# A change to a kernel

A Trainium2 kernel in raw Bass. Each change is traced through the code before it is run; then its result is given, and at the end why.

## The inputs

From the reference program:

~~~python
kernel_name = 'mk_macaron_d4_jaxref_r8_82cc13'
~~~

The reference program's inputs, by name, type and shape:

~~~text
L0_attn_x: float32 [2, 512, 256]
L0_attn_q_w: float32 [256, 256]
L0_attn_k_w: float32 [256, 256]
L0_attn_v_w: float32 [256, 256]
L0_attn_g_w: float32 [256, 256]
L0_attn_out_w: float32 [256, 256]
L0_attn_fc1_w: float32 [256, 1024]
L0_attn_fc1_b: float32 [1024]
L0_attn_fc2_w: float32 [1024, 256]
L0_attn_fc2_b: float32 [256]
L0_attn_retn_norm_w: float32 [256]
L0_attn_final_norm_w: float32 [256]
L0_ffn_wg_router: float32 [32, 256]
L0_ffn_w_gate: float32 [32, 256, 176]
L0_ffn_w_up: float32 [32, 256, 176]
L0_ffn_w_down: float32 [32, 176, 256]
L0_ffn_ws_gate: float32 [256, 352]
L0_ffn_ws_up: float32 [256, 352]
L0_ffn_ws_down: float32 [352, 256]
L1_attn_Wq: float32 [256, 256]
L1_attn_bq: float32 [256]
L1_attn_Wk: float32 [256, 256]
L1_attn_bk: float32 [256]
L1_attn_Wv: float32 [256, 256]
L1_attn_bv: float32 [256]
L1_attn_Wo: float32 [256, 256]
L1_attn_bo: float32 [256]
L1_attn_Wi: float32 [256, 1]
L1_attn_bi: float32 [1]
L1_ffn_weight: float32 [256, 256]
L1_ffn_bias: float32 [256]
L2_attn_W_in: float32 [256, 1288]
L2_attn_conv_w: float32 [768, 4]
L2_attn_conv_b: float32 [768]
L2_attn_dt_bias: float32 [8]
L2_attn_A_log: float32 [8]
L2_attn_D_param: float32 [8]
L2_attn_norm_w: float32 [512]
L2_attn_W_out: float32 [512, 256]
L2_ffn_wg: float32 [256, 8]
L2_ffn_W: float32 [8, 256, 256]
L2_ffn_b: float32 [8, 256]
L3_attn_in_proj_w: float32 [256, 8512]
L3_attn_conv_w: float32 [4352, 4]
L3_attn_conv_b: float32 [4352]
L3_attn_dt_bias: float32 [64]
L3_attn_A_log: float32 [64]
L3_attn_D_param: float32 [64]
L3_attn_norm_w: float32 [4096]
L3_attn_out_proj_w: float32 [4096, 256]
L3_ffn_gate_w: float32 [8, 256]
L3_ffn_w1: float32 [8, 256, 176]
L3_ffn_w2: float32 [8, 176, 256]
L3_ffn_w3: float32 [8, 256, 176]
L3_ffn_sw1: float32 [256, 176]
L3_ffn_sw2: float32 [176, 256]
L3_ffn_sw3: float32 [256, 176]
~~~

## The kernel

This version passes the check below. Parts that the changes do not touch are left out, as marked.

~~~python
from contextlib import ExitStack, nullcontext
from itertools import chain
import concourse.bass as bass
from concourse import mybir
ALU = mybir.AluOpType
ACT = mybir.ActivationFunctionType
F32 = mybir.dt.float32
F32R = mybir.dt.float32r
BF16 = mybir.dt.bfloat16
U32 = mybir.dt.uint32
AX = mybir.AxisListType.X
STAGES = ["moe0", "ret", "moe0", "bin", "attn", "bin", "moe2", "ssd2", "moe2", "moe3", "ssd3", "moe3"]
EPS = 1e-5
NT = 8
WP, GU = 1248, 736
CAP = 384
HALF = 4
MAIN = 256
# ... lines 19 to 22 left out
        self.sem, self.n, self.at = sem, 0, {}
# ... lines 24 to 33 left out
class Engine:
    def __init__(self, done, sure=False, e=None):
        self.e, self.done, self.last, self.seen, self.sure = e or Dry(), done, None, {}, sure
    def wait_ge(self, signal, *label):
        value = signal.at[label] if label and self.sure else signal.at.get(label, 0) if label else signal.n
        if value > self.seen.get(signal, 0):
            self.seen[signal] = value
            self.e.wait_ge(signal.sem, value)
    def then_inc(self, signal, *label, by=1):
        signal.n += by
        if label:
            signal.at[label] = signal.n
        if self.last is not None:
            self.last.then_inc(signal.sem, by)
        return self
    def frees(self, bank):
        bank.readers.append((self.done, self.done.n))
        return self
    def mark(self, *label):
        self.done.at[label] = self.done.n
    def mm(self, o, l, r, start, stop):
        self.last = self.e.matmul(o, l, r, start=start, stop=stop, skip_group_check=True)
        return self
    def tr(self, o, a, ident):
        self.last = self.e.transpose(o, a, ident)
        return self
    def act(self, o, a, f, **kw):
        self.last = self.e.activation(o, a, f, **kw)
        return self
    def tt(self, o, a, b, op):
        self.last = self.e.tensor_tensor(o, a, b, op)
        return self
    def ts(self, o, a, s1, op0, s2=None, op1=None, **kw):
        self.last = self.e.tensor_scalar(o, a, s1, s2, op0, **(dict(kw, op1=op1) if op1 is not None else kw))
        return self
    def stt(self, o, a, s, b, op0, op1, **kw):
        self.last = self.e.scalar_tensor_tensor(out=o, in0=a, scalar=s, in1=b, op0=op0, op1=op1, **kw)
        return self
    def red(self, o, a, op):
        self.last = self.e.tensor_reduce(o, a, AX, op)
        return self
    def rcp(self, o, a):
        self.last = self.e.reciprocal(o, a)
        return self
    def copy(self, o, a):
        self.last = self.e.tensor_copy(o, a)
        return self
    def bn(self, o, a):
        self.last = self.e.bn_stats(o, a)
        return self
    def bn_end(self, o, a):
        self.last = self.e.bn_aggr(o, a)
        return self
    def top8(self, o, a):
        self.last = self.e.max(o, a)
        return self
    def replace(self, o, found, a, x):
        self.last = self.e.match_replace(o, found, a, x)
        return self
    def ttr(self, **kw):
        self.last = self.e.tensor_tensor_reduce(**kw)
        return self
    def memset(self, o, x):
        self.last = self.e.memset(o, x)
        return self
    def dma(self, o, i):
        self.last = self.e.dma_start(o, i)
        return self
    def gather(self, out, out_off, in_, in_off):
        def at(ap):
            return None if ap is None else bass.IndirectOffsetOnAxis(ap=ap, axis=0)
        self.last = self.e.indirect_dma_start(out=out, out_offset=at(out_off), in_=in_, in_offset=at(in_off))
# ... lines 106 to 114 left out
    def take(self, pe, *key):
        k = len(self.order)
        b = Bank(k, self.aps[k % 8])
        self.order.append(b)
        self.uses[key] = b
        if k >= 8 and len(self.old) > k:
            assert self.old[k - 8].readers
            for signal, value in self.old[k - 8].readers:
                if value > pe.seen.get(signal, 0):
                    pe.seen[signal] = value
                    pe.e.wait_ge(signal.sem, value)
        return b.ap
    def of(self, *key):
        return self.uses[key]
# ... lines 129 to 138 left out
def cols(t):
    return slice(t * 128, (t + 1) * 128)
def build(nc, D, out):
    ctx = ExitStack()
    with ctx:
        def sb(name, shape, dt=F32):
            return ctx.enter_context(nc.sbuf_tensor(name, shape, dt))
# ... lines 146 to 149 left out
        PE, V, A, G = (sig(n) for n in ("pe_done", "dve_done", "act_done", "pool_done"))
        banks = [ctx.enter_context(nc.psum_tensor(f"ps{i}", [128, 512], F32)) for i in range(8)]
        ps = Psum([b[:, :] for b in banks])
        X = sb("X", [128, NT, 256])
        cst = sb("cst", [128, 5, 128])
        ident, tri, stri, iota, stl = (cst[:, i, :] for i in range(5))
        ones = sb("ones", [128, 128])
        triB = sb("triB", [128, 2, 128], BF16)
        striB, onesB = triB[:, 0, :], triB[:, 1, :]
        pidx = sb("pidx", [128, 1])
        epsc = sb("epsc", [128, 1])
        lst = sb("lst", [128, NT, 6])
        lmv = sb("lmv", [128, NT, 2])
        lrs = sb("lrs", [128, 2, NT])
        NWORK, NWT = 13768, 25328
        views = {}
        def region(name, n, cut=None):
            with ExitStack() as over:
                views[name] = [(lo, hi, over.enter_context(nc.sbuf_tensor(f"{name}_r{lo}", [128, hi - lo], F32R)))
                               for lo, hi in ([(0, cut), (cut, n)] if cut else [(0, n)])]
            return sb(name, [128, n])[:, :]
        ering = region("ering", 5 * WP).rearrange("p (a b) -> p a b", a=5)
        work = region("work", NWORK)
        CUT = 17296
        wt = region("wt", NWT, CUT)
        H = region("H", NT * 256).rearrange("p (t d) -> p t d", t=NT)
        hT = region("hT", 2048).rearrange("p (c n) -> p c n", c=2)
        top = {"work": 0, "wt": 0}
# ... lines 178 to 182 left out
        def carve(region, shape):
            n = 1
            for s in shape:
                n *= s
            t, size = (work, NWORK) if region == "work" else (wt, NWT)
            o = top[region]
            top[region] = o + n
            assert top[region] <= size, (region, top[region])
            return shaped(t[:, o:o + n], shape)
        def W(*shape):
            return carve("work", shape)
        def rnd(a):
            for lo, hi, t in views[a.tensor.name]:
                if lo <= a.offset < hi:
                    ap = [list(x) for x in a.ap]
                    assert a.offset + sum((n - 1) * abs(st) for st, n in ap[1:]) < hi
                    ap[0][0] = hi - lo
                    return bass.AP(tensor=t, offset=a.offset - lo, ap=ap)
        def f32(a):
            return rnd(a).bitcast(F32)
        def mm3(pe, o, l, r, start, stop):
            l, r = [rnd(x) for x in l], [rnd(x) for x in r]
            pe.mm(o, l[0], r[0], start, False)
            pe.mm(o, l[0], r[1], False, False)
            return pe.mm(o, l[1], r[0], False, stop)
# ... lines 208 to 211 left out
        def bc(ap, shape):
            return ap.to_broadcast(shape)
        wts, wdma = {}, {}
        def weights(key, names):
            wdma[key] = sig("w_" + key)
            todo = []
            for n, shape, bcast in names:
                wts[n] = carve("wt", shape)
                todo.append((wts[n], D[n].partition_broadcast(128) if bcast else D[n]))
            return todo
# ... lines 222 to 232 stand in the diff
                                       ("ret_Gx", (4, 68), 0), ("ret_nw", (2,), 0), ("ret_fw", (2,), 0),
                                       ("ret_fc1b", (8,), 0), ("ret_fc2b", (256,), 1)])
        wload["bin"] = weights("bin", [("bin_w", (2, 256), 0), ("bin_b", (256,), 1)])
        wload["attn"] = weights("attn", [("attn_wq", (2, 512), 0), ("attn_wk", (2, 512), 0), ("attn_wv", (2, 256), 0),
                                         ("attn_wo", (4, 256), 0), ("attn_bq", (4,), 0), ("attn_bk", (4,), 0),
                                         ("attn_wi", (2,), 0), ("attn_bi", (1,), 1), ("attn_bv", (256,), 1),
                                         ("attn_bo", (256,), 1)])
        top["wt"] = max(top["wt"], CUT)
        early_end = top["wt"]
        wload["moe2"] = weights("moe2", [("moe2_wr", (2, 8), 0), ("moe2_w", (8, 2, 256), 0), ("moe2_b", (256,), 0)])
        wload["ssd2"] = ssd_weights("ssd2", 512, 8, [("ssd2_wg", (3072,), 0)])
        def load_weights(sp, key):
            for a, src in wload[key]:
                sp.dma(a, src).then_inc(wdma[key], "all", by=16)
        s_cst, s_x, s_ecap = sig("cst_in"), sig("x_in"), sig("ecap_in")
        s_out = sig("x_out")
# ... lines 249 to 256 stand in the diff
            return A if t % 2 == 0 else V
        def need_hT(pe, si, tiles):
            for t in tiles:
                pe.wait_ge(hT_by(t), "hT", si, t)
# ... lines 261 to 461 left out
        def routing_scratch():
            r, at = Box(), [0]
# ... lines 464 to 684 left out
        for si in (0, 2):
# ... lines 686 to 792 left out
        flat = sgs.rearrange("p a b -> p (a b)")
# ... lines 794 to 1037 left out
        M1.R, M1.t1 = W(4, 4, 17), W(4, 4, 17)
# ... lines 1039 to 1377 left out
        M4.col, M4.cge, M4.cgt, M4.eqb, M4.msk, M4.pre, M4.pos = (W(2, 4) for _ in range(7))
# ... lines 1379 to 1384 left out
        flat = [ering[:, j, i * 512:(i + 1) * 512] for j in range(5) for i in range(2)]
# ... lines 1386 to 1466 left out
        def a_attn(a, si):
# ... lines 1468 to 1477 left out
            for s in order[si]:
                a_step(a, s)
                t = s[-1]
                if s[0] == "scores":
                    mx, dn, rc = m_.mx[t % 4], m_.dn[t % 4], m_.rc[t % 4]
                    for r in range(4):
# ... lines 1484 to 1489 left out
                        for m in range(4):
                            h = 4 * r + m
                            a.act(p[:, m, :], b.ap[:, cols(m)], ACT.Exp, scale=0.25, bias=mx[:, h:h + 1],
                                  accum_out=dn[:, h:h + 1]).then_inc(A)
# ... lines 1494 to 1511 left out
        def v_attn(v, si):
# ... lines 1513 to 1533 left out
            msk, pre = m_.msk, m_.pre
# ... lines 1535 to 1843 left out
        def g_moe3(g, si):
# ... lines 1845 to 1847 left out
            for e in range(9):
                w = ering[:, e % 4, :]
                g.wait_ge(A, "w", si, e)
                g.tt(rnd(w), w, f32(M5.wh[e % 3]), ALU.subtract).then_inc(G, "w", si, e)
        def sp_expert3(sp, si, e):
            sp.dma(ering[:, e % 4, :], D["moe3_w"][e]).then_inc(esem[e % 4], si, e, by=16)
        def sp_moe3(sp, si):
# ... lines 1855 to 1858 left out
            for s in order[si]:
# ... lines 1860 to 1919 stand in the diff
            q = SSD[STAGES[si]]
            todo, begun = [], set()
            def front(j):
# ... lines 1923 to 1959 left out
            while units or live:
# ... lines 1961 to 1980 left out
                if units:
                    u = unit(*units.pop(0))
# ... lines 1983 to 1990 stand in the diff
            return slice(b * 512, b * 512 + 512)
        def state_of(j, c4):
            return 3 * j + c4
# ... lines 1994 to 2043 left out
        def a_conv(a, si, q, done, key, ci, o):
            b = ps.of(*key)
            a.wait_ge(done, *key)
            a.act(o, b.ap, ACT.Identity, scale=wts[q.key + "_cw"][:, ci, 3:4], bias=wts[q.key + "_cb"][:, ci:ci + 1])
            a.then_inc(A, "conv", *key)
        def v_conv(v, si, q, key, ci, o):
            b = ps.of(*key)
            v.wait_ge(A, "conv", *key)
            for s in (1, 2, 3):
                v.stt(o[:, s:512], b.ap[:, 0:512 - s], wts[q.key + "_cw"][:, ci, 3 - s:4 - s], o[:, s:512], ALU.mult, ALU.add)
                v.then_inc(V, "conv", *key)
                if s < 3:
                    v.wait_ge(V)
            v.frees(b)
        def pe_front(pe, si, q, j, seg):
# ... lines 2059 to 2063 left out
            wx, wz = q.xz[g % 2][:, :, 0:512], q.xz[g % 2][:, :, 512:1024]
            for i in {0: (0,), 1: (1,), 2: (2,), 3: (3,)}.get(seg, ()):
                b = ps.take(pe, "xq", si, j, i)
                pe.wait_ge(V, "x_split", si, g)
                for t in range(4 * b_, 4 * b_ + 4):
                    pe.wait_ge(V, "hl", si, t)
                for c in range(2):
                    mm3(pe, b, (q.xhi[:, c, cols(i)], wx[:, c, cols(i)]),
                        (H[:, 4 * b_:4 * b_ + 4, cols(c)], hT[:, c, half_cols(b_)]), c == 0, c == 1)
# ... lines 2073 to 2087 stand in the diff
            last = b_ == 1 and g + 1 < q.ng
            if seg == 2:
                four = q.dA[:, 4 * b_:4 * b_ + 4, g * 8:g * 8 + 8]
                a.wait_ge(V, "dA", si)
# ... lines 2092 to 2094 left out
                a.then_inc(A, "dA4", si, j)
            elif seg == 3:
                b, sc = ps.of("cumT", si, j), wts["scan_c"]
                if j:
                    a.wait_ge(V, "L", si, j - 1)
                a.wait_ge(PE, "cumT", si, j)
                a.act(rnd(q.hi), b.ap[:, 0:128], ACT.Copy).then_inc(A)
                a.act(q.ca, b.ap[:, 0:128], ACT.Identity, scale=sc[:, 0:1], bias=sc[:, 1:2]).then_inc(A)
# ... lines 2103 to 2134 stand in the diff
                wo, hi, nw = q.out[g % 2], q.wohi[g % 2], wts[q.key + "_nw"]
                if q.key == "ssd3":
                    a.wait_ge(s_wo[g % 2], "in", g)
                if g >= 2:
                    a.wait_ge(PE, "wo", si, 8 * (g - 2) + 7)
                for i in range(4):
                    a.act(rnd(hi[:, i, :]), wo[:, i, :], ACT.Copy, scale=nw[:, g * 4 + i:g * 4 + i + 1])
                    a.then_inc(A, "o_split", si, g)
        def a_split_x(a, si, q, g):
# ... lines 2144 to 2156 stand in the diff
            v.wait_ge(A, name, si, g)
            v.tt(rnd(w), w, f32(q.xhi if name == "x_split" else q.zhi), ALU.subtract).then_inc(V, name, si, g)
        def v_front(v, si, q, j, seg):
# ... lines 2160 to 2184 stand in the diff
                    v.stt(rnd(wo[:, i, :]), wo[:, i, :], nw[:, g * 4 + i:g * 4 + i + 1], f32(hi[:, i, :]), ALU.mult, ALU.subtract)
                    v.then_inc(V, "o_split", si, g)
        def pe_unit(pe, si, q, j, c4, seg):
            (g, b_), n = q.jobs[j], 4 * j + c4
# ... lines 2189 to 2204 stand in the diff
                    pe.wait_ge(A, "Btok", si, b_)
                    pe.mm(b, q.Btok[:, b_, c4, :], q.xw[state_of(j, c4) % 2], True, True).then_inc(PE, "S", si, n)
                b = ps.take(pe, "y", si, n)
# ... lines 2208 to 2229 stand in the diff
                if n >= 2:
                    a.wait_ge(PE, "y", si, n - 2)
# ... lines 2232 to 2267 stand in the diff
                if c4 < 3:
                    b, m = ps.of("S", si, n), state_of(j, c4)
                    new = q.st[m % 2]
                    if m >= 2:
                        v.wait_ge(PE, "off", si, unit_of(m - 2) + 1)
                    if c4 == 0:
                        v.wait_ge(PE, "S", si, n)
                        v.copy(new, b.ap).then_inc(V, "S", si, n).frees(b)
# ... lines 2276 to 2283 left out
                    v.tt(y, y, b.ap, ALU.add).then_inc(V, "y2", si, n).frees(b)
                else:
# ... lines 2286 to 2299 stand in the diff
                if g == 0:
                    v.copy(q.yacc[:, t, :], b.ap[:, 0:256]).then_inc(V, "yacc", si, t).frees(b)
                else:
# ... lines 2303 to 2311 stand in the diff
                v.wait_ge(V)
                v.stt(X[:, t, :], q.yacc[:, t, :], q.rs[:, 2, t:t + 1], X[:, t, :], ALU.mult, ALU.add).then_inc(V, "X", si, t)
        def g_unit(g_, si, q, j, c4, seg):
            (g, b_), n, t = q.jobs[j], 4 * j + c4, 4 * q.jobs[j][1] + c4
            heads = slice(g * 8, g * 8 + 8)
            if seg == 1:
                x = v8(q.xt[j % 2][:, c4, :])
                g_.wait_ge(A, "xt", si, j, c4)
                if n >= 2:
                    g_.wait_ge(PE, "y", si, n - 2)
                g_.tt(v8(q.xq[n % 2]), x, bc(q.dt[:, t, heads].unsqueeze(2), [128, 8, 64]), ALU.mult).then_inc(G, "xq", si, n)
                if c4 < 3:
                    m = state_of(j, c4)
# ... lines 2325 to 2334 stand in the diff
                g_.wait_ge(V, "S", si, n - 1)
# ... lines 2336 to 2346 stand in the diff
            e.wait_ge(A, "wd", si)
            e.wait_ge(V, "wd", si)
# ... lines 2349 to 2373 left out
        def a_ssd(a, si):
            q = SSD[STAGES[si]]
            for s in order[si]:
# ... lines 2377 to 2379 left out
                elif s[0] == "z_split":
                    a_split_z(a, si, q, s[1])
                elif s[0] == "softplus":
# ... lines 2383 to 2397 stand in the diff
                elif s[0] == "ready":
# ... lines 2399 to 2405 left out
        def v_ssd(v, si):
            q = SSD[STAGES[si]]
            for s in order[si]:
                v_step(v, s)
# ... lines 2410 to 2417 stand in the diff
                         bc(wts[q.key + "_dtb"].unsqueeze(1), [128, NT, q.nh]), ALU.add).then_inc(V, "dtr", si).frees(b)
                elif s[0] == "dA":
                    v.wait_ge(A, "ln", si)
                    v.stt(q.dt, q.dtr, 0.0, q.cum, ALU.max, ALU.add).then_inc(V)
                    v.wait_ge(V)
                    v.stt(q.dA, q.dt, -1.0, bc(q.nA.unsqueeze(1), [128, NT, q.nh]), ALU.mult, ALU.mult).then_inc(V, "dA", si)
                elif s[0] == "cum":
# ... lines 2425 to 2430 left out
                    v.tt(q.wd, q.wd, q.dt, ALU.mult).then_inc(V, "wd", si)
# ... lines 2432 to 2437 left out
                elif s[0] == "unit":
# ... lines 2439 to 2446 stand in the diff
                elif s[0] == "front":
# ... lines 2448 to 2456 stand in the diff
        def sp_ssd(sp, si):
            q = SSD[STAGES[si]]
            if q.key == "ssd2":
# ... lines 2460 to 2474 stand in the diff
                        sp.wait_ge(PE, "wo", si, 4 * s[1] + 3)
# ... lines 2476 to 2486 left out
        def tensor(pe):
# ... lines 2488 to 2494 left out
            for si, name in enumerate(STAGES):
                enter(pe, si)
                run[name](pe, si)
                pe.mark("end", si)
        def vector(v):
# ... lines 2500 to 2506 stand in the diff
                v_step(v, s)
            v.mark("end", -1)
# ... lines 2509 to 2526 left out
        def gpsimd(g):
# ... lines 2528 to 2534 left out
            for si, name in enumerate(STAGES):
                enter(g, si)
                run[name](g, si)
                g.mark("end", si)
        def sync(sp):
# ... lines 2540 to 2546 stand in the diff
            sp.wait_ge(V, "zero")
            for i in range(NJ):
                sp.dma(slot_rows(xe, i), zeros).then_inc(s_fill, "in", by=16)
            sp.dma(slot_rows(ye, NJ), zeros).then_inc(s_yfill, "in", by=16)
# ... lines 2551 to 2587 left out
def tables():
# ... lines 2589 to 2591 left out
    c["cst"] = np.stack([np.eye(128), p[:, None] <= p[None, :], p[:, None] < p[None, :],
                         np.broadcast_to(p[None, :], (128, 128)),
                         p[:, None] > p[None, :]], 1).astype(np.float32)
    own = (np.arange(8)[None, :, None] * 128 + p[:, None, None]) * 32 + np.arange(32)
# ... lines 2596 to 2606 stand in the diff
    ang = np.repeat(1.0 / 10000.0 ** np.linspace(0.0, 1.0, 8), 2).astype(np.float32)
# ... lines 2608 to 2623 left out
    G = np.zeros((128, 4, 4))
# ... lines 2625 to 2629 left out
def layout(I):
    import numpy as np
    o = dict(tables())
    def rows(w):
        k = w.shape[0] // 128
        return w.reshape(k, 128, -1).transpose(1, 0, 2)
    def cols(v):
        return v.reshape(-1, 128).T
# ... lines 2638 to 2682 left out
    for key, pre, di, nh, wi, wo in (("ssd2", "L2_attn_", 512, 8, "W_in", "W_out"),
                                     ("ssd3", "L3_attn_", 4096, 64, "in_proj_w", "out_proj_w")):
        w = rows(I[pre + wi])
        ng = nh // 8
        gs = []
        wout = rows(I[pre + wo])
        for g in range(ng):
            xz = np.concatenate([w[:, :, di + 512 * g:di + 512 * g + 512], w[:, :, 512 * g:512 * g + 512]], 2)
# ... lines 2691 to 2693 left out
        o[key + "_wdt"] = w[:, :, 2 * di + 256:]
# ... lines 2695 to 2701 stand in the diff
    import concourse.bacc as bacc
# ... lines 2703 to 2705 left out
    D = {n: nc.dram_tensor("in_" + n, a.shape, mybir.dt.from_np(a.dtype), kind="ExternalInput").ap()
# ... lines 2707 to 2711 left out
~~~

## The check

Each version is built for the chip and then run in the instruction-level simulator with its race detector on. The run must end, and the outputs must be finite and agree with the reference within bounds. A version can fail by a data race, a semaphore race, a deadlock, NaN or inf, wrong values, a read of memory that it has not written, or a refusal by the build. The simulator fills memory that was never written with NaN and refuses most reads of bytes that still belong to an earlier tile.

## Change 1, to the kernel above

~~~diff
--- before.py
+++ after.py
@@ -222,11 +222,11 @@
         def ssd_weights(key, di, nh, wg):
             return weights(key, [(key + "_wdt", (2, nh), 0), (key + "_wbc", (2, 256), 0), (key + "_cw", (di // 128 + 2, 4), 0),
                                  (key + "_cb", (di // 128 + 2,), 0), (key + "_nw", (di // 128,), 0),
-                                 (key + "_dtb", (nh,), 1), (key + "_Al", (nh,), 1), (key + "_D", (nh,), 1)] + wg)
+                                 (key + "_dtb", (nh,), 1), (key + "_Al", (nh,), 1), (key + "_D", (di // 128,), 0)] + wg)
         wload = {}
         wload["moe0"] = weights("moe0", [("moe0_wr", (2, 32), 0)])
         wload["moe3"] = weights("moe3", [("moe3_wr", (2, 8), 0)])
-        wload["ssd3"] = ssd_weights("ssd3", 4096, 64, [("scan_c", (14,), 0)])
+        wload["ssd3"] = ssd_weights("ssd3", 4096, 64, [("scan_c", (28,), 0)])
         mark = top["wt"]
         wload["ret"] = weights("ret", [("ret_wqkvg", (2, 1024), 0), ("ret_ow", (2, 256), 0), ("ret_fc1", (2, 1024), 0),
                                        ("ret_fc2", (8, 256), 0), ("ret_cos", (4, 512), 0), ("ret_sin", (4, 512), 0),
@@ -249,8 +249,9 @@
         get, wk = sb("get", [128, NT, 6], U32), sb("wk", [128, NT, 6])
         xe = nc.dram_tensor("xe", (ROWS, 256), F32).ap()
         ye = nc.dram_tensor("ye", (SLOTS, 256), F32).ap()
-        ecap, zero = sb("ecap", [128, 288]), sb("zero", [128, 256])
-        zeros = bc(zero[:, :].unsqueeze(1), [128, 32, 256])
+        early = sb("early", [128, 544])[:, :]
+        ecap, zero = early[:, 0:288], early[:, 288:544]
+        zeros = bc(zero.unsqueeze(1), [128, 32, 256])
         most, over = sb("most", [128, 1])[:, :], sb("over", [128, 1], U32)[:, :]
         joined = nc.dram_tensor("joined", (1, 1), F32).ap()
         def hT_by(t):
@@ -1860,60 +1861,55 @@
                 if s[0] == "next" and s[1] + 4 < 9:
                     sp.wait_ge(PE, "down", si, s[1], 3)
                     sp_expert3(sp, si, s[1] + 4)
+        def fl(a):
+            return a.rearrange("p t h -> p (t h)")
         def ssd_buffers(key, di, nh):
             q = Box()
             ng = nh // 8
-            top["work"], top["wt"] = 0, mark
-            room = [[ering[:, i, :], 0] for i in range(5)]
-            limit = NWT if key == "ssd3" else early_end
+            flat = ering.rearrange("p a b -> p (a b)")
+            room = [[flat, 0, 5 * WP], [work, 0, NWORK], [wt, mark, CUT], [wt, CUT, NWT if key == "ssd3" else early_end], [early, 0, 544]]
             def pick(*shape):
                 n = 1
                 for x in shape:
                     n *= x
                 for r in room:
-                    if r[1] + n <= WP:
+                    if r[1] + n <= r[2]:
                         r[1] += n
                         return shaped(r[0][:, r[1] - n:r[1]], shape)
-                o = top["wt"]
-                if o + n <= limit and not o < CUT < o + n:
-                    return carve("wt", shape)
-                if top["work"] + n <= NWORK:
-                    return carve("work", shape)
-                top["wt"] = max(o, CUT)
-                return carve("wt", shape)
+                raise ValueError((key, shape, [(r[1], r[2], r[2]-r[1]) for r in room]))
             def some(n, *shape):
                 return [pick(*shape) for _ in range(n)]
             q.key, q.di, q.nh, q.ng, q.nc4 = key, di, nh, ng, di // 128
-            q.dtr, q.dt, q.dA, q.cum, q.ec, q.wd, q.cd = some(7, NT, nh)
             if key == "ssd3":
-                q.xz, q.out = some(2, 2, 1024), some(2, 4, 256)
+                q.xz, q.out = [pick(2, 1024)] * 2, some(2, 4, 256)
             else:
                 w = wts["ssd2_wg"]
                 q.xz = [w[:, 0:2048].rearrange("p (c n) -> p c n", c=2)]
                 q.out = [w[:, 2048:3072].rearrange("p (c n) -> p c n", c=4)]
-            q.xt, q.sz = some(2, 4, 512), some(2, 4, 512)
-            q.xc, q.yacc = pick(4, 512), pick(NT, 256)
+            q.xc, q.xt, q.sz = some(2, 4, 512), some(2, 4, 512), some(2, 4, 512)
+            q.yacc = pick(NT, 256) if ng > 1 else H
             q.BT, q.CT = some(2, 2, 512)
+            q.acc = q.BT.rearrange("p a (b n) -> p (a b) n", n=128)
             q.Btok, q.STm = some(2, 2, 4, 128)
             q.xhi, q.zhi = some(2, 2, 512)
-            q.wohi = some(2, 4, 256)
-            q.E = some(2, 8, 128)
-            q.R, q.L = some(2, 8, 128), some(2, 4, 128)
+            q.wohi = some(min(ng, 2), 4, 256)
+            q.E, q.R = some(2, 8, 128), some(2, 8, 128)
+            q.R2, q.L = some(2, 4, 128), some(2, 4, 128)
+            q.st, q.y, q.h, q.hl, q.xq, q.xw = (some(2, 512) for _ in range(6))
+            q.EC, q.sq, q.sel = pick(512), pick(512), pick(4, 128)
+            q.dtr, q.dt, q.dA, q.cum, q.wd, q.cd = some(6, NT, nh)
             if nh == 64:
-                spare = q.dtr.rearrange("p t h -> p (t h)")
+                spare = fl(q.dtr)
                 q.T, q.hi, q.ca = [spare[:, 0:128], spare[:, 128:256]], spare[:, 256:384], spare[:, 384:512]
+                q.xd = fl(q.cum)
             else:
-                q.T, (q.hi, q.ca) = some(2, 128), some(2, 128)
-            q.cb, q.dA4, q.eye, q.no = some(4, 128)
-            q.st, q.y, q.h, q.hl, q.xq, q.xw = (some(2, 512) for _ in range(6))
-            q.xd = q.cum.rearrange("p t h -> p (t h)") if nh == 64 else pick(512)
-            q.nA = pick(nh)
-            q.ssq, q.rs = pick(NT, ng), pick(3, NT)
+                q.T, (q.hi, q.ca), q.xd = some(2, 128), some(2, 128), pick(512)
+            q.cb, q.dA4, q.Lp = some(3, 128)
+            q.nA, q.rs = pick(nh), pick(3, NT)
             q.jobs = [(g, b) for g in range(ng) for b in range(2)]
             q.n8 = NT * nh
             return q
         SSD = {"ssd2": ssd_buffers("ssd2", 512, 8)}
-        assert top["wt"] <= early_end
         SSD["ssd3"] = ssd_buffers("ssd3", 4096, 64)
         s_xz, s_wo = [sig(f"xz_in{i}") for i in range(2)], [sig(f"wo_in{i}") for i in range(2)]
         def ssd_order(si):
@@ -1983,8 +1979,8 @@
                     next(u)
                     live.append(u)
             return todo
-        def fl(a):
-            return a.rearrange("p t h -> p (t h)")
+        def four(a):
+            return a.rearrange("p (q n) -> p q n", q=4)
         def v8(a):
             return a.rearrange("p (h d) -> p h d", d=64)
         def half_cols(b):
@@ -2073,15 +2069,16 @@
                 pe.then_inc(PE, "xq", si, j, i)
             for name, c4 in {4: (("z", 0), ("z", 1)), 5: (("xt", 0), ("z", 2), ("z", 3), ("xt", 1)),
                              6: (("xt", 2), ("xt", 3))}.get(seg, ()):
-                b, t = ps.take(pe, name, si, j, c4), 4 * b_ + c4
+                b = ps.take(pe, name, si, j, c4)
                 if name == "z":
                     pe.wait_ge(V, "z_split", si, g)
                     for c in range(2):
-                        mm3(pe, b, (H[:, t, cols(c)], hT[:, c, cols(t)]), (q.zhi[:, c, :], wz[:, c, :]), c == 0, c == 1)
+                        mm3(pe, b, (q.zhi[:, c, cols(c4)], wz[:, c, cols(c4)]),
+                            (H[:, 4 * b_:4 * b_ + 4, cols(c)], hT[:, c, half_cols(b_)]), c == 0, c == 1)
                 else:
-                    pe.wait_ge(A, "xc", si, j, 1)
+                    pe.wait_ge(A, "xc", si, j)
                     for i in range(4):
-                        pe.tr(b[:, cols(i)], q.xc[:, i, cols(c4)], ident)
+                        pe.tr(b[:, cols(i)], q.xc[j % 2][:, i, cols(c4)], ident)
                 pe.then_inc(PE, name, si, j, c4)
         def a_front(a, si, q, j, seg):
             g, b_ = q.jobs[j]
@@ -2103,32 +2100,28 @@
                 a.act(q.cb, b.ap[:, 0:128], ACT.Identity, scale=sc[:, 3:4], bias=sc[:, 4:5])
                 a.then_inc(A, "cumT", si, j).frees(b)
             if seg < 4:
-                if j:
-                    a.wait_ge(PE, "xt", si, j - 1, 3)
-                a_conv(a, si, q, PE, ("xq", si, j, seg), g * 4 + seg, q.xc[:, seg, :])
-                if seg == 2:
-                    a.wait_ge(V, "conv", "xq", si, j, 1)
-                    a.act(q.xc[:, 0:2, :], q.xc[:, 0:2, :], ACT.Silu).then_inc(A, "xc", si, j, 0)
-                elif seg == 3 and last:
-                    a_split_x(a, si, q, g + 1)
+                if j >= 2:
+                    a.wait_ge(PE, "xt", si, j - 2, 3)
+                    a.wait_ge(G, "xd", si, 4 * (j - 2) + 3)
+                a_conv(a, si, q, PE, ("xq", si, j, seg), g * 4 + seg, q.xc[j % 2][:, seg, :])
             elif seg == 4:
                 a.wait_ge(V, "conv", "xq", si, j, 3)
-                a.act(q.xc[:, 2:4, :], q.xc[:, 2:4, :], ACT.Silu).then_inc(A, "xc", si, j, 1)
+                a.act(q.xc[j % 2], q.xc[j % 2], ACT.Silu).then_inc(A, "xc", si, j)
                 if j >= 2:
                     a.wait_ge(V, "yz", si, 4 * (j - 2) + 3)
-            for name, c4 in {4: (("z", 0), ("z", 1)), 5: (("xt", 0), ("z", 2), ("z", 3), ("split", 0), ("xt", 1)),
+            if seg == 1 and b_ == 0 and g:
+                a_split_z(a, si, q, g)
+            elif seg == 6 and last:
+                a_split_x(a, si, q, g + 1)
+            for name, c4 in {4: (("z", 0), ("z", 1)), 5: (("xt", 0), ("z", 2), ("z", 3), ("xt", 1)),
                              6: (("xt", 2), ("xt", 3))}.get(seg, ()):
-                if name == "split":
-                    if last:
-                        a_split_z(a, si, q, g + 1)
-                    continue
                 b = ps.of(name, si, j, c4)
                 a.wait_ge(PE, name, si, j, c4)
                 if name == "z":
                     a.act(q.sz[j % 2][:, c4, :], b.ap, ACT.Silu)
                 else:
                     if j >= 2:
-                        a.wait_ge(G, "xd", si, 4 * (j - 2) + 3)
+                        a.wait_ge(G, "xw", si, 4 * (j - 2) + 3)
                     a.act(q.xt[j % 2][:, c4, :], b.ap, ACT.Copy)
                 a.then_inc(A, name, si, j, c4).frees(b)
             if seg == 6 and b_ == 0:
@@ -2144,13 +2137,13 @@
             if g:
                 a.wait_ge(PE, "xq", si, 2 * g - 1, 3)
             if q.key == "ssd3":
-                a.wait_ge(s_xz[g % 2], "in", g)
+                a.wait_ge(s_xz[0], "in", g)
             a.act(rnd(q.xhi), q.xz[g % 2][:, :, 0:512], ACT.Copy).then_inc(A, "x_split", si, g)
         def a_split_z(a, si, q, g):
             if g:
                 a.wait_ge(PE, "z", si, 2 * g - 1, 3)
             if q.key == "ssd3":
-                a.wait_ge(s_xz[g % 2], "in", g)
+                a.wait_ge(s_xz[1], "in", g)
             a.act(rnd(q.zhi), q.xz[g % 2][:, :, 512:1024], ACT.Copy).then_inc(A, "z_split", si, g)
         def v_split(v, si, q, g, name):
             w = q.xz[g % 2][:, :, 0:512] if name == "x_split" else q.xz[g % 2][:, :, 512:1024]
@@ -2160,25 +2153,21 @@
             g, b_ = q.jobs[j]
             last = b_ == 1 and g + 1 < q.ng
             if seg == 3:
-                sc, L = wts["scan_c"], q.L[j % 2]
+                sc = wts["scan_c"]
                 v.wait_ge(A, "cumT", si, j)
                 if j >= 2:
                     v.wait_ge(G, "R", si, j - 2)
-                    v.wait_ge(PE, "E", si, 4 * (j - 2) + 3, 1)
-                else:
-                    v.wait_ge(G, "L", si)
+                if j:
+                    v.wait_ge(G, "L", si, j - 1)
                 v.stt(rnd(q.T[j % 2]), f32(q.hi), sc[:, 2:3], q.ca, ALU.mult, ALU.add).then_inc(V, "T", si, j)
-                for i in range(4):
-                    rows = slice(32 * i, 32 * i + 32)
-                    v.stt(rnd(L)[rows, i, :], f32(q.hi)[rows, :], sc[rows, 5:6], q.cb[rows, :], ALU.mult, ALU.add)
-                    v.then_inc(V, "L", si, j)
+                v.stt(q.Lp, f32(q.hi), sc[:, 5:6], q.cb, ALU.mult, ALU.add).then_inc(V, "L", si, j)
             if seg < 4:
-                v_conv(v, si, q, ("xq", si, j, seg), g * 4 + seg, q.xc[:, seg, :])
-            if seg == 3 and last:
+                v_conv(v, si, q, ("xq", si, j, seg), g * 4 + seg, q.xc[j % 2][:, seg, :])
+            if seg == 1 and b_ == 0 and g:
+                v_split(v, si, q, g, "z_split")
+            elif seg == 6 and last:
                 v_split(v, si, q, g + 1, "x_split")
-            elif seg == 5 and last:
-                v_split(v, si, q, g + 1, "z_split")
-            elif seg == 6 and b_ == 0:
+            if seg == 6 and b_ == 0:
                 wo, hi, nw = q.out[g % 2], q.wohi[g % 2], wts[q.key + "_nw"]
                 v.wait_ge(A, "o_split", si, g)
                 for i in range(4):
@@ -2189,16 +2178,20 @@
             if seg == 1:
                 for u in range(2):
                     b = ps.take(pe, "E", si, n, u)
-                    pe.wait_ge(V, "L", si, j)
                     pe.wait_ge(G, "R", si, j)
-                    pe.mm(b, rnd(q.eye), bc(rnd(q.no).unsqueeze(1), [128, 4, 128]), True, False)
                     pe.mm(b, rnd(q.L[j % 2][:, c4, :]), rnd(q.R[j % 2][:, 4 * u:4 * u + 4, :].rearrange("p h n -> p (h n)")),
-                          False, True).then_inc(PE, "E", si, n, u)
+                          True, True).then_inc(PE, "E", si, n, u)
+                if c4 > 0:
+                    b = ps.take(pe, "EC", si, n)
+                    pe.mm(b, rnd(q.sel[:, c4, :]), rnd(q.R2[j % 2].rearrange("p q n -> p (q n)")), True, True)
+                    pe.then_inc(PE, "EC", si, n)
             elif seg == 2:
                 if c4 > 0:
                     b = ps.take(pe, "off", si, n)
                     pe.wait_ge(V, "S", si, n - 1)
-                    pe.mm(b, q.CT[:, b_, cols(c4)], q.st[state_of(j, c4 - 1) % 2], True, True).then_inc(PE, "off", si, n)
+                    for i in range(4):
+                        pe.mm(b[:, cols(i)], q.st[state_of(j, c4 - 1) % 2][:, cols(i)], q.CT[:, b_, cols(c4)], True, True)
+                    pe.then_inc(PE, "off", si, n)
                 if c4 < 3:
                     b = ps.take(pe, "S", si, n)
                     pe.wait_ge(G, "xw", si, n)
@@ -2208,22 +2201,22 @@
                 pe.wait_ge(V, "W", si, n)
                 pe.wait_ge(G, "xq", si, n)
                 for h in range(8):
-                    pe.mm(b[:, h * 64:(h + 1) * 64], q.E[n % 2][:, h, :], q.xq[n % 2][:, h * 64:(h + 1) * 64], True, True)
+                    strip = slice(64 * (h % 2), 64 * (h % 2) + 64)
+                    pe.mm(b[strip, cols(h // 2)], q.xq[n % 2][:, h * 64:(h + 1) * 64], q.E[n % 2][:, h, :], True, True)
                 pe.then_inc(PE, "y", si, n)
-            elif seg == 3:
-                b = ps.take(pe, "yT", si, n)
-                pe.wait_ge(V, "yz", si, n)
-                for i in range(4):
-                    pe.tr(b[:, cols(i)], q.y[n % 2][:, cols(i)], ident)
-                pe.then_inc(PE, "yT", si, n)
             elif seg == 4:
                 b = ps.take(pe, "wo", si, n)
-                pe.wait_ge(V, "hl2", si, n)
+                pe.wait_ge(G, "hl2", si, n)
                 pe.wait_ge(V, "o_split", si, g)
                 for i in range(4):
                     mm3(pe, b[:, 0:256], (q.h[n % 2][:, cols(i)], q.hl[n % 2][:, cols(i)]),
                         (q.wohi[g % 2][:, i, :], q.out[g % 2][:, i, :]), i == 0, i == 3)
                 pe.then_inc(PE, "wo", si, n)
+            elif seg == 5:
+                t = 4 * b_ + c4
+                b = ps.take(pe, "ssq", si, t)
+                pe.wait_ge(G, "ssq", si, n)
+                pe.mm(b[:, 0:1], q.acc[:, t, :], ones[:, 0:1], True, True).then_inc(PE, "ssq", si, t)
         def a_unit(a, si, q, j, c4, seg):
             (g, b_), n, t = q.jobs[j], 4 * j + c4, 4 * q.jobs[j][1] + c4
             if seg == 1:
@@ -2232,36 +2225,46 @@
                 for u in range(2):
                     b = ps.of("E", si, n, u)
                     a.wait_ge(PE, "E", si, n, u)
-                    a.act(q.E[n % 2][:, 4 * u:4 * u + 4, :], b.ap.rearrange("p (h n) -> p h n", h=4), ACT.Exp)
-                    a.then_inc(A, "E", si, n, u).frees(b)
+                    a.act(q.E[n % 2][:, 4 * u:4 * u + 4, :], b.ap.rearrange("p (h n) -> p h n", h=4), ACT.Abs)
+                    a.then_inc(A).frees(b)
+                a.wait_ge(A)
+                a.act(q.E[n % 2], q.E[n % 2], ACT.Exp, scale=-1.0).then_inc(A, "E", si, n)
+                if c4 > 0:
+                    b = ps.of("EC", si, n)
+                    a.wait_ge(PE, "EC", si, n)
+                    if n >= 2:
+                        a.wait_ge(V, "y0", si, n - 1 if c4 > 1 else n - 2)
+                    a.act(q.EC, b.ap, ACT.Exp).then_inc(A, "EC", si, n).frees(b)
             elif seg == 3:
-                b, y = ps.of("yT", si, n), q.y[n % 2]
-                a.wait_ge(PE, "yT", si, n)
+                a.wait_ge(V, "yz", si, n)
                 if n >= 2:
                     a.wait_ge(PE, "wo", si, n - 2)
-                a.act(rnd(q.h[n % 2]), b.ap, ACT.Copy).then_inc(A, "h", si, n)
-                a.act(y, y, ACT.Square, accum_out=q.ssq[:, t, g:g + 1]).then_inc(A, "ssq", si, n)
+                a.act(rnd(q.h[n % 2]), q.y[n % 2], ACT.Copy).then_inc(A, "h", si, n)
+                if n:
+                    a.wait_ge(G, "ssq", si, n - 1)
+                a.act(q.sq, q.y[n % 2], ACT.Square).then_inc(A, "sq", si, n)
             elif seg == 5:
-                a.wait_ge(V, "ssq", si, t)
-                a.act(q.rs[:, 1, t:t + 1], q.rs[:, 0, t:t + 1], ACT.Sqrt, bias=epsc[:, 0:1], scale=1.0 / q.di)
-                a.then_inc(A, "rms", si, t)
+                b = ps.of("ssq", si, t)
+                a.wait_ge(PE, "ssq", si, t)
+                a.act(q.rs[:, 1, t:t + 1], b.ap[:, 0:1], ACT.Sqrt, bias=epsc[:, 0:1], scale=1.0 / q.di)
+                a.then_inc(A, "rms", si, t).frees(b)
         def v_unit(v, si, q, j, c4, seg):
             (g, b_), n, t = q.jobs[j], 4 * j + c4, 4 * q.jobs[j][1] + c4
             heads, y = slice(g * 8, g * 8 + 8), q.y[n % 2]
             if seg == 1:
                 E = q.E[n % 2]
-                v.wait_ge(A, "E", si, n, 1)
+                v.wait_ge(A, "E", si, n)
                 v.wait_ge(V, "BC", si, b_)
                 v.tt(E, E, bc(q.STm[:, b_, c4, :].unsqueeze(1), [128, 8, 128]), ALU.mult).then_inc(V, "W", si, n)
             elif seg == 2:
                 if n >= 2:
-                    v.wait_ge(PE, "yT", si, n - 2)
-                    v.wait_ge(A, "ssq", si, n - 2)
+                    v.wait_ge(G, "hl2", si, n - 2)
+                    v.wait_ge(A, "sq", si, n - 2)
                 if c4 > 0:
                     b = ps.of("off", si, n)
                     v.wait_ge(PE, "off", si, n)
-                    v.tt(v8(y), v8(b.ap), bc(q.ec[:, t, heads].unsqueeze(2), [128, 8, 64]), ALU.mult)
-                    v.then_inc(V).frees(b)
+                    v.wait_ge(A, "EC", si, n)
+                    v.tt(y, b.ap, q.EC, ALU.mult).then_inc(V, "y0", si, n).frees(b)
                     v.wait_ge(V)
                     v.wait_ge(G, "xd", si, n)
                     v.tt(y, y, q.xd, ALU.add).then_inc(V, "y1", si, n)
@@ -2286,14 +2289,8 @@
                     v.wait_ge(G, "xd", si, n)
                     v.tt(y, b.ap, q.xd, ALU.add).then_inc(V, "y2", si, n).frees(b)
                 v.wait_ge(V)
-                v.wait_ge(A, "z", si, j, c4)
-                v.tt(y, y, q.sz[j % 2][:, c4, :], ALU.mult).then_inc(V, "yz", si, n)
-            elif seg == 3:
-                b = ps.of("yT", si, n)
-                v.wait_ge(A, "h", si, n)
-                if n >= 2:
-                    v.wait_ge(PE, "wo", si, n - 2)
-                v.tt(rnd(q.hl[n % 2]), b.ap, f32(q.h[n % 2]), ALU.subtract).then_inc(V, "hl2", si, n).frees(b)
+                v.wait_ge(A, "z", si, j, 3)
+                v.tt(four(y), four(y), q.sz[j % 2][:, :, cols(c4)], ALU.mult).then_inc(V, "yz", si, n)
             elif seg == 4:
                 b = ps.of("wo", si, n)
                 v.wait_ge(PE, "wo", si, n)
@@ -2303,9 +2300,6 @@
                     v.wait_ge(V, "add", si, g - 1, t)
                     v.tt(q.yacc[:, t, :], q.yacc[:, t, :], b.ap[:, 0:256], ALU.add).then_inc(V, "yacc", si, t).frees(b)
                 v.mark("add", si, g, t)
-                if g == q.ng - 1:
-                    v.wait_ge(A, "ssq", si, n)
-                    v.red(q.rs[:, 0, t:t + 1], q.ssq[:, t, :], ALU.add).then_inc(V, "ssq", si, t)
             elif seg == 6:
                 v.wait_ge(A, "rms", si, t)
                 v.rcp(q.rs[:, 2, t:t + 1], q.rs[:, 1, t:t + 1]).then_inc(V)
@@ -2325,10 +2319,12 @@
                     if m >= 2:
                         g_.wait_ge(PE, "S", si, unit_of(m - 2))
                     g_.tt(v8(q.xw[m % 2]), x, bc(q.wd[:, t, heads].unsqueeze(2), [128, 8, 64]), ALU.mult)
-                    g_.then_inc(G, "xw", si, n)
+                    g_.then_inc(G)
+                g_.mark("xw", si, n)
                 if n:
                     g_.wait_ge(V, "y2", si, n - 1)
-                g_.tt(v8(q.xd), x, bc(wts[q.key + "_D"][:, heads].unsqueeze(2), [128, 8, 64]), ALU.mult).then_inc(G, "xd", si, n)
+                g_.tt(four(q.xd), q.xc[j % 2][:, :, cols(c4)], bc(wts[q.key + "_D"][:, 4 * g:4 * g + 4].unsqueeze(2), [128, 4, 128]),
+                      ALU.mult).then_inc(G, "xd", si, n)
             elif seg == 2 and 0 < c4 < 3:
                 m = state_of(j, c4)
                 new, old = q.st[m % 2], q.st[(m + 1) % 2]
@@ -2336,11 +2332,31 @@
                 if m >= 2:
                     g_.wait_ge(PE, "off", si, unit_of(m - 2) + 1)
                 g_.tt(v8(new), v8(old), bc(q.cd[:, t, heads].unsqueeze(2), [128, 8, 64]), ALU.mult).then_inc(G, "state", si, n)
+            elif seg == 3:
+                sq, acc = q.sq, q.acc[:, t, :]
+                g_.wait_ge(A, "h", si, n)
+                if n >= 2:
+                    g_.wait_ge(PE, "wo", si, n - 2)
+                g_.tt(rnd(q.hl[n % 2]), q.y[n % 2], f32(q.h[n % 2]), ALU.subtract).then_inc(G, "hl2", si, n)
+                g_.wait_ge(A, "sq", si, n)
+                g_.wait_ge(PE, "BC", si, 1)
+                g_.tt(sq[:, 0:256], sq[:, 0:256], sq[:, 256:512], ALU.add).then_inc(G)
+                g_.wait_ge(G)
+                if g == 0:
+                    g_.tt(acc, sq[:, 0:128], sq[:, 128:256], ALU.add).then_inc(G, "ssq", si, n)
+                else:
+                    g_.tt(sq[:, 0:128], sq[:, 0:128], sq[:, 128:256], ALU.add).then_inc(G)
+                    g_.wait_ge(G)
+                    g_.tt(acc, acc, sq[:, 0:128], ALU.add).then_inc(G, "ssq", si, n)
         def g_front(g, si, q, j, seg):
             if seg == 3:
                 if j >= 2:
                     g.wait_ge(PE, "E", si, 4 * (j - 2) + 3, 1)
-                g.wait_ge(V, "T", si, j)
+                g.wait_ge(V, "L", si, j)
+                g.tt(rnd(q.L[j % 2]), bc(wts["scan_c"][:, 14:18].unsqueeze(2), [128, 4, 128]),
+                     bc(q.Lp.unsqueeze(1), [128, 4, 128]), ALU.mult).then_inc(G, "L", si, j)
+                g.tt(rnd(q.R2[j % 2]), bc(wts["scan_c"][:, 18:22].unsqueeze(2), [128, 4, 128]),
+                     bc(f32(q.T[j % 2]).unsqueeze(1), [128, 4, 128]), ALU.mult).then_inc(G)
                 g.tt(rnd(q.R[j % 2]), bc(wts["scan_c"][:, 6:14].unsqueeze(2), [128, 8, 128]),
                      bc(f32(q.T[j % 2]).unsqueeze(1), [128, 8, 128]), ALU.mult).then_inc(G, "R", si, j)
         def ready(e, si):
@@ -2383,15 +2399,13 @@
                     a.wait_ge(V, "dtr", si)
                     a.act(q.cum, q.dtr, ACT.Abs).then_inc(A)
                     a.wait_ge(A)
-                    a.act(q.ec, q.cum, ACT.Exp, scale=-1.0).then_inc(A)
+                    a.act(q.wd, q.cum, ACT.Exp, scale=-1.0).then_inc(A)
                     a.act(q.nA, wts[q.key + "_Al"], ACT.Exp).then_inc(A)
                 elif s[0] == "dA":
                     a.wait_ge(A)
-                    a.act(q.cum, q.ec, ACT.Ln, bias=ones[:, 0:1]).then_inc(A, "ln", si)
+                    a.act(q.cum, q.wd, ACT.Ln, bias=ones[:, 0:1]).then_inc(A, "ln", si)
                 elif s[0] == "cum":
                     b = ps.of("all", si)
-                    a.wait_ge(V, "cum", si)
-                    a.act(q.ec, q.cum, ACT.Exp).then_inc(A)
                     a.wait_ge(V, "end-cum", si)
                     a.act(fl(q.cd), b.ap[:, 0:q.n8], ACT.Exp).then_inc(A).frees(b)
                     a.act(q.wd, q.wd, ACT.Exp).then_inc(A, "wd", si)
@@ -2410,8 +2424,10 @@
                 if s[0] in ("x_split", "z_split"):
                     v_split(v, si, q, s[1], s[0])
                 elif s[0] == "softplus":
-                    v.copy(rnd(q.eye), ident).then_inc(V)
-                    v.ts(rnd(q.no), stl, -1e30, ALU.mult).then_inc(V)
+                    sc = wts["scan_c"]
+                    v.tt(rnd(q.sel).rearrange("p c (u n) -> p c u n", u=2),
+                         bc(sc[:, 22:26].unsqueeze(2).unsqueeze(3), [128, 4, 2, 64]),
+                         bc(sc[:, 26:28].unsqueeze(1).unsqueeze(3), [128, 4, 2, 64]), ALU.mult).then_inc(V)
                     b = ps.of("dt", si)
                     v.wait_ge(PE, "dt", si)
                     v.tt(q.dtr, b.ap[:, 0:q.n8].rearrange("p (t h) -> p t h", h=q.nh),
@@ -2439,8 +2455,6 @@
                     v_unit(v, si, q, *s[1:])
         def g_ssd(g, si):
             q = SSD[STAGES[si]]
-            for L in q.L:
-                g.memset(f32(L), 0.0).then_inc(G, "L", si)
             for s in order[si]:
                 if s[0] == "ready":
                     ready(g, si)
@@ -2448,9 +2462,9 @@
                     g_front(g, si, q, *s[1:])
                 elif s[0] == "unit":
                     g_unit(g, si, q, *s[1:])
-        def sp_xz(sp, q, g):
-            src = D["ssd3_wg"][g][:, 0:2048].rearrange("p (c n) -> p c n", c=2)
-            sp.dma(q.xz[g % 2], src).then_inc(s_xz[g % 2], "in", g, by=16)
+        def sp_xz(sp, q, g, i):
+            src = D["ssd3_wg"][g][:, 0:2048].rearrange("p (c n) -> p c n", c=2)[:, :, 512 * i:512 * i + 512]
+            sp.dma(q.xz[0][:, :, 512 * i:512 * i + 512], src).then_inc(s_xz[i], "in", g, by=16)
         def sp_wo(sp, q, g):
             src = D["ssd3_wg"][g][:, 2048:3072].rearrange("p (c n) -> p c n", c=4)
             sp.dma(q.out[g % 2], src).then_inc(s_wo[g % 2], "in", g, by=16)
@@ -2460,15 +2474,17 @@
                 return
             for s in (PE, V, A, G):
                 sp.wait_ge(s, "end", si - 1)
+            for i in range(2):
+                sp_xz(sp, q, 0, i)
             for g in range(2):
-                sp_xz(sp, q, g)
                 sp_wo(sp, q, g)
             for s in order[si]:
-                if s[0] == "front" and s[2] == 5:
+                if s[0] == "front" and s[2] in (3, 5):
                     g, b_ = q.jobs[s[1]]
-                    if b_ == 1 and g + 2 < q.ng:
-                        sp.wait_ge(PE, "z", si, s[1], 3)
-                        sp_xz(sp, q, g + 2)
+                    if b_ == 1 and g + 1 < q.ng:
+                        i = (s[2] - 3) // 2
+                        sp.wait_ge(PE, ("xq", "z")[i], si, s[1], 3)
+                        sp_xz(sp, q, g + 1, i)
                 elif s[0] == "unit" and s[3] == 4 and s[2] == 3:
                     g, b_ = q.jobs[s[1]]
                     if b_ == 1 and g + 2 < q.ng:
@@ -2500,7 +2516,7 @@
             v.memset(ones[:, :], 1.0).then_inc(V)
             v.memset(epsc[:, :], EPS).then_inc(V)
             v.memset(onesB, 1.0).then_inc(V)
-            v.memset(zero[:, :], 0.0).then_inc(V, "zero")
+            v.memset(zero, 0.0).then_inc(V, "zero")
             v.wait_ge(s_cst, "all")
             v.copy(striB, stri).then_inc(V, "begin")
             for s in begin:
@@ -2540,7 +2556,7 @@
             sp.dma(cst[:, :, :], D["cst"]).then_inc(s_cst, "all", by=16)
             sp.dma(pidx[:, :], D["pidx"]).then_inc(s_cst, "all", by=16)
             sp.dma(X[:, :, :], D["L0_attn_x"]).then_inc(s_x, "X", by=16)
-            sp.dma(ecap[:, :], D["ecap"]).then_inc(s_ecap, "all", by=16)
+            sp.dma(ecap, D["ecap"]).then_inc(s_ecap, "all", by=16)
             load_weights(sp, "moe0")
             for e in (32, 33):
                 sp_expert(sp, 0, e)
@@ -2596,11 +2612,15 @@
     c["ecap"] = np.concatenate([np.broadcast_to(np.arange(32) * CAP + 1, (128, 32)),
                                 SLOTS + 1 + own.reshape(128, 256)], 1).astype(np.float32)
     c["pidx"] = p[:, None].astype(np.float32)
-    r, sc = p % 32, np.zeros((128, 14))
+    r, sc = p % 32, np.zeros((128, 28))
     hi, lo, one, neg = r < 8, (r >= 8) & (r < 16), r >= 16, (r >= 16) & (r < 24)
     sc[:, 0], sc[:, 1], sc[:, 2] = lo, one, hi * 1.0 - lo
     sc[:, 3], sc[:, 4], sc[:, 5] = -1.0 * (r >= 24), r < 16, 1.0 * (r >= 24) - neg
     sc[:, 6:14] = r[:, None] % 8 == np.arange(8)
+    sc[:, 14:18] = p[:, None] // 32 == np.arange(4)
+    sc[:, 18:22] = r[:, None] % 8 // 2 == np.arange(4)
+    sc[:, 22:26] = (p[:, None] // 32 == np.arange(4)) & (r < 16)[:, None]
+    sc[:, 26:28] = p[:, None] % 2 == np.arange(2)
     c["scan_c"] = sc.astype(np.float32)
     tok = np.arange(4)[None, :, None] * 128 + p[:, None, None]
     c["before"] = (np.arange(512)[None, None, :] < tok).astype(np.float32)
@@ -2695,7 +2715,7 @@
         o[key + "_cw"] = rows(I[pre + "conv_w"])
         o[key + "_cb"] = cols(I[pre + "conv_b"])
         o[key + "_nw"] = cols(I[pre + "norm_w"])
-        o[key + "_dtb"], o[key + "_Al"], o[key + "_D"] = I[pre + "dt_bias"], I[pre + "A_log"], I[pre + "D_param"]
+        o[key + "_dtb"], o[key + "_Al"], o[key + "_D"] = I[pre + "dt_bias"], I[pre + "A_log"], cols(np.repeat(I[pre + "D_param"], 64))
     return {k: np.ascontiguousarray(v) for k, v in o.items()}
 def kernel(**inputs):
     import numpy as np
~~~

### Trace

1. Hunks in order.
- `_D` becomes a (di//128,) column table; `scan_c` grows from 14 to 28.
- `ecap` and `zero` become slices of `early` [128, 544].
- `ssd_buffers`: first-fit `room` list; one xz buffer; two xc buffers; yacc = H when ng is 1; `acc` over BT; new R2, EC, sq, sel, Lp; ec, eye, no, ssq dropped.
- z is produced channel-major; xc waits change; the splits move to seg 6 and seg 1.
- L is built on GpSimd from Lp.
- E is Abs then Exp(-x); EC bank added; off and y transposed; yT dropped; hl and the square sums move to GpSimd; a PE `ssq` matmul is added.
- `wd` replaces `ec` in softplus; `sp_xz` loads halves; tables extended.

2. Space. ssd3 weights: 128+512+136+34+32+64+64+32+28 = 1030, so mark = 64+16+1030 = 1110. ret 11292, bin 768, attn 4107 give 17277, under CUT 17296. moe2 4368 and ssd2 3654 reach 25318, under 25328.

3. First fit for ssd3 (words). ering 6240: xz 2048, out 2048, xc0 2048, leaving 96. work 13768: xc1, xt, sz 10240, yacc 2048, BT 1024, leaving 456. wt from 1110 (16186): CT, Btok, STm, xhi, zhi, wohi, E, R, R2, L take 13312; st and y reach 15360; h0 reaches 15872; 314 left. wt from CUT (8032): h1, hl, xq, xw, EC, sq, sel, dtr, dt, dA, cum, wd reach 7680; 352 left. cd 512 goes to early. cb, dA4, Lp go to work (72 left); nA and rs go to ering. No `ValueError`.

4. Does any `rnd` operand land in early, which has no entry in `views`? Only cd does, and nothing rounds it. dtr, holding T and hi, sits in wt. For ssd2, xc, xt0 and dtr fill ering; xt1, sz, BT to wohi, five 64-word tables and T0 fill work; the rest needs under 16186. Early is unused. No pick straddles CUT, so the `rnd` assertion holds.

5. Layout of y. `b[strip, cols(h // 2)]` puts head h on partitions 64*(h%2), block h//2, that is channel 64h. The Trainium skill's TensorE page ties the column tile to the output's start partition, 0/32/64/96; 64 is legal. Each matmul has start True and nothing accumulates over it, so the cleared written bits lose nothing. off gives channels by tokens, xc and sz have the same block order, and h is already the lhsT that wo needs. D is `cols(np.repeat(D, 64))`, matching `4 * g:4 * g + 4`.

6. EC values. sel keeps rows of strip c4 with r<16 and p%2 = u; R2 keeps r%8//2 = q. The sum is hi + lo of head 2q+u, the cumulative sum at each token. The sel write has three free dimensions on each side, which is legal.

7. E values. For key at or before query the exponent is nonpositive, so exp(-|x|) is the old value. The other triangle now gives values up to 1 instead of 0, so correctness needs STm masked. Its writer is left out; the old -1e30 would also be needed against overflow times zero, so it does not settle the question.

8. EC buffer. At n=2 ACT waits y0 of 1; at n=3 y0 of 2; at n=5 (c4=1) y0 of 3; n=1 waits nothing. Every label belongs to a unit with c4>0. The y0 of n-1 is in seg 2, and the printed loop starts a new unit after the live ones; GpSimd seg 1 already waits `y2` of n-1. No cycle appears.

9. Is R2 overwritten too early? `g_front` waits `PE "E"` of unit 4(j-2)+3, u=1, yet the EC matmul that reads R2 follows that increment. The remaining chain is V L of j, which follows ACT cumT of j, which follows PE cumT of j. PE counts in order, so its EC precedes cumT if front j seg 3 follows that unit's seg 1. ACT at front j seg 0 waits G `xd` of that same unit, and the front runs in job j-1's rounds. This closes, subject to the left-out `front`.

10. L and T. V rewrites Lp after G L of j-1. T[j%2] waits G R of j-2, and R comes after R2. PE's lost V L wait is covered because R follows L on GpSimd and G waited V L. sel precedes V L on V.

11. xc, xt, z. xc[j%2] waits PE xt and G xd of j-2. xt waits `xw` of 4(j-2)+3, marked after xq even for c4=3. V waits z 3 of j before using all four blocks; the sz rewrite waits yz of j-2.

12. y, h, hl, sq. V's rewrite of y waits G hl2 and ACT sq of n-2. ACT's h waits PE wo of n-2, which followed hl2. sq waits G ssq of n-1. PE wo waits G hl2, and G's self-waits cover the adds.

13. acc over BT. The write waits `PE "BC", si, 1`. PE's ssq matmul waits G ssq at the last group, and ACT reads its bank and frees it. Could unit 0's wait stall if BC 1 came in a later step? That placement is left out; both blocks being done before the units would fit.

14. yacc = H in ssd2. Tile t is written after PE wo, which needed sz, so the z and x matmuls of its half are done. Job 1 reads H tiles 4 to 7 only, while job 0 writes 0 to 3. The next stage's H tile follows X of t.

15. Single xz buffer. Half 0 is reloaded after PE xq of 2g+1, half 1 after PE z of 2g+1; each has its own semaphore and one transfer in flight, so 16(g+1) is unambiguous. ACT waits it, V waits ACT, PE waits V. The splits at seg 6 and seg 1 follow the reload steps and precede their matmuls. wohi of length 1 serves g=0 only.

16. softplus. wd holds exp(-|x|), read by Ln before V rewrites it after `ln`; the later Exp waits `end-cum`. xd over cum waits through `ready`.

17. Weighing. No fault was found on the printed lines. The riskiest new access is GpSimd's rewrite of R2, closed by the cumT chain through `v.wait_ge(A, "cumT", si, j)`. What is left open is the STm mask and the BC 1 position. A pass is forecast, with wrong values or a hang as the residue.

Verdict before the run: it passes the check (chance of passing: 75 in 100).

### Result

The version passed the check. It also gave the right result on a Trainium2 chip.

## Why change 1 passed

A near version was refused by the build:

~~~text
AssertionError: ran out of SBUF while allocating tensor ecap (dt.float32[128, 288]); need 1152B, have 640B (base=228704, top=229344)
  line 2726, in kernel: build(nc, D, out)
  line 253, in build: ecap, zero = sb("ecap", [128, 288]), sb("zero", [128, 256])
  line 145, in sb: return ctx.enter_context(nc.sbuf_tensor(name, shape, dt))
~~~

From that version to this one (the hunks that bear on the fault; 6 others are left out):

~~~diff
--- before.py
+++ after.py
@@ -162,5 +162,5 @@
         lmv = sb("lmv", [128, NT, 2])
         lrs = sb("lrs", [128, 2, NT])
-        NWORK, NWT = 13768, 25808
+        NWORK, NWT = 13768, 25328
         views = {}
         def region(name, n, cut=None):
@@ -227,5 +227,5 @@
         wload["moe0"] = weights("moe0", [("moe0_wr", (2, 32), 0)])
         wload["moe3"] = weights("moe3", [("moe3_wr", (2, 8), 0)])
-        wload["ssd3"] = ssd_weights("ssd3", 4096, 64, [("scan_c", (22,), 0), ("scan_s", (4, 128), 0)])
+        wload["ssd3"] = ssd_weights("ssd3", 4096, 64, [("scan_c", (28,), 0)])
         mark = top["wt"]
         wload["ret"] = weights("ret", [("ret_wqkvg", (2, 1024), 0), ("ret_ow", (2, 256), 0), ("ret_fc1", (2, 1024), 0),
@@ -251,6 +250,7 @@
         xe = nc.dram_tensor("xe", (ROWS, 256), F32).ap()
         ye = nc.dram_tensor("ye", (SLOTS, 256), F32).ap()
-        ecap, zero = sb("ecap", [128, 288]), sb("zero", [128, 256])
-        zeros = bc(zero[:, :].unsqueeze(1), [128, 32, 256])
+        early = sb("early", [128, 544])[:, :]
+        ecap, zero = early[:, 0:288], early[:, 288:544]
+        zeros = bc(zero.unsqueeze(1), [128, 32, 256])
         most, over = sb("most", [128, 1])[:, :], sb("over", [128, 1], U32)[:, :]
         joined = nc.dram_tensor("joined", (1, 1), F32).ap()
@@ -1868,5 +1868,5 @@
             ng = nh // 8
             flat = ering.rearrange("p a b -> p (a b)")
-            room = [[flat, 0, 5 * WP], [work, 0, NWORK], [wt, mark, CUT], [wt, CUT, NWT if key == "ssd3" else early_end]]
+            room = [[flat, 0, 5 * WP], [work, 0, NWORK], [wt, mark, CUT], [wt, CUT, NWT if key == "ssd3" else early_end], [early, 0, 544]]
             def pick(*shape):
                 n = 1
@@ -1888,10 +1888,10 @@
                 q.out = [w[:, 2048:3072].rearrange("p (c n) -> p c n", c=4)]
             q.xc, q.xt, q.sz = some(2, 4, 512), some(2, 4, 512), some(2, 4, 512)
-            q.yacc = pick(NT, 256)
+            q.yacc = pick(NT, 256) if ng > 1 else H
             q.BT, q.CT = some(2, 2, 512)
             q.acc = q.BT.rearrange("p a (b n) -> p (a b) n", n=128)
             q.Btok, q.STm = some(2, 2, 4, 128)
             q.xhi, q.zhi = some(2, 2, 512)
-            q.wohi = some(2, 4, 256)
+            q.wohi = some(min(ng, 2), 4, 256)
             q.E, q.R = some(2, 8, 128), some(2, 8, 128)
             q.R2, q.L = some(2, 4, 128), some(2, 4, 128)
@@ -2425,5 +2425,8 @@
                     v_split(v, si, q, s[1], s[0])
                 elif s[0] == "softplus":
-                    v.copy(rnd(q.sel), wts["scan_s"]).then_inc(V)
+                    sc = wts["scan_c"]
+                    v.tt(rnd(q.sel).rearrange("p c (u n) -> p c u n", u=2),
+                         bc(sc[:, 22:26].unsqueeze(2).unsqueeze(3), [128, 4, 2, 64]),
+                         bc(sc[:, 26:28].unsqueeze(1).unsqueeze(3), [128, 4, 2, 64]), ALU.mult).then_inc(V)
                     b = ps.of("dt", si)
                     v.wait_ge(PE, "dt", si)
~~~

The tightest place is SBUF. The near version's message gives `ecap` 1152 B needed and 640 B left, so the allocator's bound is stated by the message. Its lines differ in `NWT` 25808 against 25328: 480 words, 1920 B. Since `early` holds 288 + 256 = 544 words, the same 2176 B as `ecap` plus `zero`, the base before it becomes 226784 and its end 228960, with 384 B left under 229344.

`NWT` can be smaller because `scan_s`, 512 words of weights, became six columns of `scan_c`, and `sel` is formed by a `v.tt`. With `scan_s`, `mark` was 1616, the early weights ended at 17783, past `CUT`, and moe2 plus ssd2 reached 25805. Now `mark` is 1110, the early weights end at 17277, and `max(top["wt"], CUT)` leads to 25318.

The shrunken `wt` leaves 352 words past `CUT` (and 314 before it), so ssd3's `cd` (512) needs `[early, 0, 544]`. For ssd2, `else H` and `some(min(ng, 2), 4, 256)` save 3072 words; without them about 18176 words would face 16186 plus `early` (not run). The passing kernel before the change was protected by the same `NWT` 25328.

The trace in hindsight. Steps 2 to 4 decided it: 1030, 1110, 17277, 25318 and the 352 words left all recount, as does `cd` landing in `early`. The whole-SBUF total was not formed. A gap remains in step 4: it checks `rnd` on `early`, but not that the last reads of `ecap` and `zero` precede ssd3's write of `cd`. Steps 7 (writer of `STm`), 9 (`front`), 13 (place of BC 1), 14 (next stage's H) and 16 (`ready`) rest wholly or partly on left-out lines. The pass settles the doubts about the mask and the BC 1 stall for the run schedule and inputs; the chip's right result supports this.

To carry over. When a table is added to a persistent weight area in a nearly full SBUF, add up where every later weight and buffer lands against the allocator's bound. When an early buffer is reused for late scratch, also check its last reader.
